# Down projection of the MLP computed token-major, with the residual folded into its PSUM group and the final transpose stage removed

A Trainium2 kernel in raw Bass, reviewed for correctness before it was run.

## The reference

~~~python
import numpy as np
import jax
import jax.numpy as jnp
def _softmax(x, axis=-1):
    return jax.nn.softmax(x, axis=axis)
def _gelu(x):
    return jax.nn.gelu(x, approximate=True)
def _silu(x):
    return jax.nn.silu(x)
def _sigmoid(x):
    return jax.nn.sigmoid(x)
def _layernorm(x, axis=-1, eps=1e-05):
    m = jnp.mean(x, axis=axis, keepdims=True)
    v = jnp.var(x, axis=axis, keepdims=True)
    return (x - m) / jnp.sqrt(v + eps)
def _scatter_add(tgt, idx, src, axis=0):
    return tgt.at[idx].add(src)
def _segment_sum(src, seg, n):
    return jax.ops.segment_sum(src, seg, n)
kernel_name = 'mk_cond_seq_d1_seqx_r8_645b6c'
def setup_inputs(seed: int=0):
    np.random.seed(seed)
    _w = jnp.asarray
    def _rec_inputs():
        import jax
        import jax.numpy as jnp
        _rk = jax.random.key(seed)
        x = -0.0002928 + 1 * jax.random.normal(jax.random.fold_in(_rk, 1), (32, 128, 128), jnp.float32)
        _lenS = 128 - jax.random.randint(jax.random.fold_in(_rk, 7), (32,), 0, max(1, 128 // 4) + 1, jnp.int32)
        _lenS2 = 128 - jax.random.randint(jax.random.fold_in(_rk, 8), (32,), 0, max(1, 128 // 4) + 1, jnp.int32)
        fside_BxSxS_0 = -1.39393e-06 + 0.999914 * jax.random.normal(jax.random.fold_in(_rk, 11), (32, 128, 128), jnp.float32)
        cond_1024 = 0.0132156 + 1.00766 * jax.random.normal(jax.random.fold_in(_rk, 12), (32, 128), jnp.float32)
        _validS = jnp.arange(128)[None, :] < _lenS[:, None]
        _validS2 = jnp.arange(128)[None, :] < _lenS2[:, None]
        _causal = jnp.tril(jnp.ones((128, 128), dtype=bool))
        mask_BxS_bk0 = jnp.logical_not(jnp.broadcast_to(_validS[:, :], (32, 128)))
        return (x, fside_BxSxS_0, cond_1024, mask_BxS_bk0)
    x, fside_BxSxS_0, cond_1024, mask_BxS_bk0 = _rec_inputs()
    def _L0_cond_setup():
        import math
        import jax, jax.numpy as jnp
        import numpy as np
        B, S, L = (4, 128, 128)
        D, H = (128, 16)
        HD = D // H
        HIDDEN = 4 * D
        ROPE_BASE = 10000.0
        EPS = 1e-06
        def rmsnorm(x, w):
            return x * jax.lax.rsqrt(jnp.mean(x * x, axis=-1, keepdims=True) + EPS) * w
        def safe_key_padding_mask(mask):
            all_pad = jnp.all(mask, axis=-1, keepdims=True)
            return jnp.where(all_pad, False, mask)
        def split_heads(x):
            b, t, _ = x.shape
            return x.reshape(b, t, H, HD).transpose(0, 2, 1, 3)
        def merge_heads(x):
            b, _, t, _ = x.shape
            return x.transpose(0, 2, 1, 3).reshape(b, t, H * HD)
        def apply_rope(x):
            t = x.shape[-2]
            pos = jnp.arange(t, dtype=jnp.float32)[:, None]
            freqs = jnp.exp(jnp.arange(0, HD, 2, dtype=jnp.float32) * (-math.log(ROPE_BASE) / HD))
            ang = pos * freqs[None, :]
            sin = jnp.sin(ang).astype(x.dtype)
            cos = jnp.cos(ang).astype(x.dtype)
            even, odd = (x[..., 0::2], x[..., 1::2])
            rot = jnp.stack((even * cos - odd * sin, even * sin + odd * cos), axis=-1)
            return rot.reshape(x.shape)
        def masked_attn(q, k, v, valid_keys):
            scores = jnp.einsum('bhqd,bhkd->bhqk', q, k) / math.sqrt(HD)
            scores = jnp.where(valid_keys[:, None, None, :], scores, jnp.finfo(scores.dtype).min)
            return jnp.einsum('bhqk,bhkd->bhqd', jax.nn.softmax(scores, axis=-1), v)
        key = jax.random.key(seed)
        ks = jax.random.split(key, 30)
        sc = 0.02
        n = lambda k, shp: jax.random.normal(k, shp, jnp.float32)
        inp = {'tokens': n(ks[0], (B, S, D)), 'seq_tokens': n(ks[1], (B, L, D)), 'modulation': n(ks[2], (B, D)), 'attn_norm_w': jnp.ones((D,), jnp.float32), 'qkv_w': n(ks[3], (3 * D, D)) * sc, 'qkv_b': jnp.zeros((3 * D,), jnp.float32), 'out_w': n(ks[4], (D, D)) * sc, 'out_b': jnp.zeros((D,), jnp.float32), 'film_w': n(ks[5], (2 * D, D)) * sc, 'film_b': jnp.zeros((2 * D,), jnp.float32), 'sq_norm_w': jnp.ones((D,), jnp.float32), 's_norm_w': jnp.ones((D,), jnp.float32), 'mha_in_w': n(ks[6], (3 * D, D)) * sc, 'mha_in_b': jnp.zeros((3 * D,), jnp.float32), 'mha_out_w': n(ks[7], (D, D)) * sc, 'mha_out_b': jnp.zeros((D,), jnp.float32), 'gate_w': n(ks[8], (D, 2 * D)) * sc, 'gate_b': jnp.zeros((D,), jnp.float32), 'ffn_norm_w': jnp.ones((D,), jnp.float32), 'gu_w': n(ks[9], (2 * HIDDEN, D)) * sc, 'gu_b': jnp.zeros((2 * HIDDEN,), jnp.float32), 'down_w': n(ks[10], (D, HIDDEN)) * sc, 'down_b': jnp.zeros((D,), jnp.float32), 'padding_mask': jax.random.bernoulli(ks[11], 0.1, (B, S)), 'seq_mask': jax.random.bernoulli(ks[12], 0.1, (B, L))}
        return inp
    _L0_cond_all = _L0_cond_setup()
    _L0_cond_in = {k: v for k, v in _L0_cond_all.items() if k in ('attn_norm_w', 'qkv_w', 'qkv_b', 'out_w', 'out_b', 'film_w', 'film_b', 'sq_norm_w', 's_norm_w', 'mha_in_w', 'mha_in_b', 'mha_out_w', 'mha_out_b', 'gate_w', 'gate_b', 'ffn_norm_w', 'gu_w', 'gu_b', 'down_w', 'down_b')}
    del _L0_cond_all
    return {'x': x, 'fside_BxSxS_0': fside_BxSxS_0, 'cond_1024': cond_1024, 'mask_BxS_bk0': mask_BxS_bk0, 'L0_cond_attn_norm_w': _L0_cond_in['attn_norm_w'], 'L0_cond_qkv_w': _L0_cond_in['qkv_w'], 'L0_cond_qkv_b': _L0_cond_in['qkv_b'], 'L0_cond_out_w': _L0_cond_in['out_w'], 'L0_cond_out_b': _L0_cond_in['out_b'], 'L0_cond_film_w': _L0_cond_in['film_w'], 'L0_cond_film_b': _L0_cond_in['film_b'], 'L0_cond_sq_norm_w': _L0_cond_in['sq_norm_w'], 'L0_cond_s_norm_w': _L0_cond_in['s_norm_w'], 'L0_cond_mha_in_w': _L0_cond_in['mha_in_w'], 'L0_cond_mha_in_b': _L0_cond_in['mha_in_b'], 'L0_cond_mha_out_w': _L0_cond_in['mha_out_w'], 'L0_cond_mha_out_b': _L0_cond_in['mha_out_b'], 'L0_cond_gate_w': _L0_cond_in['gate_w'], 'L0_cond_gate_b': _L0_cond_in['gate_b'], 'L0_cond_ffn_norm_w': _L0_cond_in['ffn_norm_w'], 'L0_cond_gu_w': _L0_cond_in['gu_w'], 'L0_cond_gu_b': _L0_cond_in['gu_b'], 'L0_cond_down_w': _L0_cond_in['down_w'], 'L0_cond_down_b': _L0_cond_in['down_b']}
def reference(x, fside_BxSxS_0, cond_1024, mask_BxS_bk0, L0_cond_attn_norm_w, L0_cond_qkv_w, L0_cond_qkv_b, L0_cond_out_w, L0_cond_out_b, L0_cond_film_w, L0_cond_film_b, L0_cond_sq_norm_w, L0_cond_s_norm_w, L0_cond_mha_in_w, L0_cond_mha_in_b, L0_cond_mha_out_w, L0_cond_mha_out_b, L0_cond_gate_w, L0_cond_gate_b, L0_cond_ffn_norm_w, L0_cond_gu_w, L0_cond_gu_b, L0_cond_down_w, L0_cond_down_b):
    import jax
    import jax.numpy as jnp
    def _L0_cond_ref(tokens, seq_tokens, modulation, attn_norm_w, qkv_w, qkv_b, out_w, out_b, film_w, film_b, sq_norm_w, s_norm_w, mha_in_w, mha_in_b, mha_out_w, mha_out_b, gate_w, gate_b, ffn_norm_w, gu_w, gu_b, down_w, down_b, padding_mask, seq_mask):
        import math
        import jax, jax.numpy as jnp
        import numpy as np
        B, S, L = (4, 128, 128)
        D, H = (128, 16)
        HD = D // H
        HIDDEN = 4 * D
        ROPE_BASE = 10000.0
        EPS = 1e-06
        def rmsnorm(x, w):
            return x * jax.lax.rsqrt(jnp.mean(x * x, axis=-1, keepdims=True) + EPS) * w
        def safe_key_padding_mask(mask):
            all_pad = jnp.all(mask, axis=-1, keepdims=True)
            return jnp.where(all_pad, False, mask)
        def split_heads(x):
            b, t, _ = x.shape
            return x.reshape(b, t, H, HD).transpose(0, 2, 1, 3)
        def merge_heads(x):
            b, _, t, _ = x.shape
            return x.transpose(0, 2, 1, 3).reshape(b, t, H * HD)
        def apply_rope(x):
            t = x.shape[-2]
            pos = jnp.arange(t, dtype=jnp.float32)[:, None]
            freqs = jnp.exp(jnp.arange(0, HD, 2, dtype=jnp.float32) * (-math.log(ROPE_BASE) / HD))
            ang = pos * freqs[None, :]
            sin = jnp.sin(ang).astype(x.dtype)
            cos = jnp.cos(ang).astype(x.dtype)
            even, odd = (x[..., 0::2], x[..., 1::2])
            rot = jnp.stack((even * cos - odd * sin, even * sin + odd * cos), axis=-1)
            return rot.reshape(x.shape)
        def masked_attn(q, k, v, valid_keys):
            scores = jnp.einsum('bhqd,bhkd->bhqk', q, k) / math.sqrt(HD)
            scores = jnp.where(valid_keys[:, None, None, :], scores, jnp.finfo(scores.dtype).min)
            return jnp.einsum('bhqk,bhkd->bhqd', jax.nn.softmax(scores, axis=-1), v)
        x = rmsnorm(tokens, attn_norm_w)
        scale, shift = jnp.split(modulation @ film_w.T + film_b, 2, axis=-1)
        x = x * (1.0 + 0.1 * jnp.tanh(scale))[:, None, :] + shift[:, None, :]
        q, k, v = jnp.split(x @ qkv_w.T + qkv_b, 3, axis=-1)
        q, k, v = (split_heads(q), split_heads(k), split_heads(v))
        q, k = (apply_rope(q), apply_rope(k))
        valid = ~safe_key_padding_mask(padding_mask)
        tokens = tokens + merge_heads(masked_attn(q, k, v, valid)) @ out_w.T + out_b
        query = rmsnorm(tokens, sq_norm_w)
        src = rmsnorm(seq_tokens, s_norm_w)
        wq, wk, wv = jnp.split(mha_in_w, 3, axis=0)
        bq, bk, bv = jnp.split(mha_in_b, 3, axis=0)
        cq = split_heads(query @ wq.T + bq)
        ck = split_heads(src @ wk.T + bk)
        cv = split_heads(src @ wv.T + bv)
        svalid = ~safe_key_padding_mask(seq_mask)
        attended = merge_heads(masked_attn(cq, ck, cv, svalid)) @ mha_out_w.T + mha_out_b
        valid_rows = jnp.any(~seq_mask, axis=1).astype(attended.dtype)[:, None, None]
        update = attended * valid_rows
        gate = jax.nn.sigmoid(jnp.concatenate([tokens, update], axis=-1) @ gate_w.T + gate_b)
        tokens = tokens + gate * update
        h = rmsnorm(tokens, ffn_norm_w)
        g, val = jnp.split(h @ gu_w.T + gu_b, 2, axis=-1)
        return tokens + jax.nn.silu(g) * val @ down_w.T + down_b
    x = _L0_cond_ref(x, fside_BxSxS_0, cond_1024, L0_cond_attn_norm_w, L0_cond_qkv_w, L0_cond_qkv_b, L0_cond_out_w, L0_cond_out_b, L0_cond_film_w, L0_cond_film_b, L0_cond_sq_norm_w, L0_cond_s_norm_w, L0_cond_mha_in_w, L0_cond_mha_in_b, L0_cond_mha_out_w, L0_cond_mha_out_b, L0_cond_gate_w, L0_cond_gate_b, L0_cond_ffn_norm_w, L0_cond_gu_w, L0_cond_gu_b, L0_cond_down_w, L0_cond_down_b, mask_BxS_bk0, mask_BxS_bk0)
    return x
_drawn_inputs = setup_inputs
def setup_inputs(seed=0):
    import zlib
    import numpy as np
    out = dict(_drawn_inputs(seed))
    spreads = {'L0_cond_attn_norm_w': (1.0, 0.6),
     'L0_cond_qkv_b': (0.0, 0.358),
     'L0_cond_out_b': (0.0, 0.1),
     'L0_cond_film_b': (0.0, 0.8),
     'L0_cond_sq_norm_w': (1.0, 0.6),
     'L0_cond_s_norm_w': (1.0, 0.6),
     'L0_cond_mha_in_b': (0.0, 0.786),
     'L0_cond_mha_out_b': (0.0, 0.1),
     'L0_cond_gate_b': (0.0, 0.8),
     'L0_cond_ffn_norm_w': (1.0, 0.6),
     'L0_cond_gu_b': (0.0, 0.8),
     'L0_cond_down_b': (0.0, 0.1)}
    factors = {'fside_BxSxS_0': 8.0,
     'cond_1024': 5.229,
     'L0_cond_qkv_w': 4.299,
     'L0_cond_film_w': 4.972,
     'L0_cond_mha_in_w': 8.0,
     'L0_cond_mha_out_w': 4.862,
     'L0_cond_gate_w': 8.0,
     'L0_cond_gu_w': 3.762,
     'L0_cond_down_w': 3.687}
    for name, (base, spread) in spreads.items():
        noise = np.random.default_rng([zlib.crc32(name.encode()), seed]).standard_normal(out[name].shape)
        drawn = base * np.exp(spread * noise) if base else spread * noise
        out[name] = jnp.asarray(drawn.astype(out[name].dtype))
    for name, factor in factors.items():
        out[name] = (out[name] * factor).astype(out[name].dtype)
    return out
~~~

## The kernel before

This version passed the check below.

Parts that the change does not touch are left out, as marked.

~~~python
import math
from contextlib import ExitStack
import concourse.bass as bass
from concourse import mybir
F32 = mybir.dt.float32
BF16 = mybir.dt.bfloat16
U8 = mybir.dt.uint8
ALU = mybir.AluOpType
ACT = mybir.ActivationFunctionType
AX = mybir.AxisListType
B, S, D = 32, 128, 128
H = 16
HD = D // H
HID = 4 * D
NG = 4
G = B // NG
T = NG * S
QH = 4
NQ = H // QH
EPS = 1e-6
SCALE = 1.0 / math.sqrt(HD)
MASKED = -1.0e38
PARTS = 3
PRODUCTS = PARTS * PARTS
R_MASK = PRODUCTS * HD
R_MAX = R_MASK + 1
TOPS = 2
R_END = R_MAX + TOPS
SELF, CROSS = 0, 1
ORDER = ((SELF, 0), (SELF, 1), (SELF, 2), (SELF, 3), (CROSS, 0), (SELF, 4), (CROSS, 1), (SELF, 5), (CROSS, 2),
         (SELF, 6), (CROSS, 3), (SELF, 7), (CROSS, 4), (CROSS, 5), (CROSS, 6), (CROSS, 7))
PHASES = len(ORDER)
UNITS = PHASES * NG
PAIRS = UNITS // 2
POS = {one: p for p, one in enumerate(ORDER)}
LEAD = 4
SETS = 3
BANKS = 7
FIRST, LAST = -3 * 16, (PHASES + 3) * 16
# ... lines 40 to 51 left out
def top_time(m):
    return 8 * m - (7 if m == 0 else 5)
def mlp(g):
    if g < 4:
        at = ((28, 33, 41, 47), (32, 35, 43, 51), (33, 37, 45, 52), (55, 56))
    else:
        m = {4: 28, 5: 23, 6: 23, 7: 18}[g]
        at = ((m, m + 2, m + 4, m + 6), (m + 1, m + 3, m + 5, m + 7), (m + 2, m + 4, m + 6, m + 8), (m + 9, m + 10))
    return tuple(tuple(after(g) + k for k in one) for one in at)
def post(g, step):
    early, late, last = {"mo": (7, 7, 6), "update": (8, 8, 7), "gate": (13, 10, 9), "tanh": (14, 11, 10),
                         "residual": (15, 12, 11), "square": (18, 13, 12), "sums": (20, 15, 13),
                         "mean": (21, 16, 14), "root": (22, 17, 15), "turn": (24, 20, 16), "normed": (25, 21, 17)}[step]
    return after(g) + (early if g < 5 else late if g < 7 else last)
W_Q, W_K, W_V, W_OUT, W_FILM, W_CQ, W_CK, W_CV, W_MO, W_GATE, W_GU, W_DOWN = 0, 1, 2, 3, 4, 6, 7, 8, 9, 10, 12, 20
N_W = 24
C_ANW, C_FB, C_QB, C_KB, C_CQB, C_CKB, C_SWAPPED = 0, 1, 3, 4, 5, 6, 7
N_C = 9
L_SNW, L_SQW, L_FNW, L_OB, L_MOB, L_GB, L_GUB, L_DB = 0, 1, 2, 3, 4, 5, 6, 14
N_L = 15
def wait(eng, sem, value):
    if value > 0:
        eng.wait_ge(sem, value)
def build(nc, x, side, cond, mask, anw, qkv_w, qkv_b, out_w, out_b, film_w, film_b, sqw, snw, in_w, in_b,
          mo_w, mo_b, gate_w, gate_b, fnw, gu_w, gu_b, down_w, down_b, cos_t, sin_t, ident_t, out):
    with ExitStack() as ctx:
        def sb(name, shape, dt=F32):
            return ctx.enter_context(nc.sbuf_tensor(name, shape, dt))
        def sem(name):
            return ctx.enter_context(nc.semaphore(name))
        mask_dram = nc.dram_tensor("mask_rows", (B * S,), BF16, kind="Internal").ap()
        w_t = sb("w_t", [D, N_W, D])
        col = sb("col", [D, 10])
        late = sb("late", [D, 16])
        half_gate_b = sb("half_gate_b", [D, 1])
        half_g_b = sb("half_g_b", [D, 4])
        v_bias = [sb(f"v_bias{p}", [S, D]) for p in (SELF, CROSS)]
        cos = sb("cos", [D, S])
        sin = sb("sin", [D, S])
        ident = sb("ident", [128, 128])
        ident_b = sb("ident_b", [128, 128], BF16)
        mean_w = sb("mean_w", [D, 32])
        cond_t = sb("cond_t", [D, B])
        film_th = sb("film_th", [D, B])
        film_mul = sb("film_mul", [D, B])
        film_add = sb("film_add", [D, B])
        valid = sb("valid", [D, B])
# ... lines 99 to 146 left out
        valid_b = spare[0:B, 768:896]
        padded = spare[0:B, 896:897]
        some_valid = spare[0:B, 897:898]
        mask_rows = spare[0:B, 960:1024].bitcast(BF16)
        mask_u8 = spare[0:B, 1024:1056].bitcast(U8)
        ones_row = spare[0:TOPS, 1088:1088 + T // 2].bitcast(BF16)
        def bank(name):
            return ctx.enter_context(nc.psum_tensor(name, [128, 512], F32))
        ps_a = [bank("ps_a0"), bank("ps_a1")]
        ps_b = [bank("ps_b0"), bank("ps_b1")]
        ps_o = bank("ps_o")
        ps_g = [bank(f"ps_g{k}") for k in range(BANKS - 4)] + ps_a + ps_b
        ident_in, tables_in, cond_in, mask_loaded, heads_in, early_in, late_in, v_bias_in = (
            sem("ident_in"), sem("tables_in"), sem("cond_in"), sem("mask_loaded"), sem("heads_in"), sem("early_in"),
            sem("late_in"), sem("v_bias_in"))
        w_qkv_in, w_film_in, w_in_in, w_late_in = sem("w_qkv_in"), sem("w_film_in"), sem("w_in_in"), sem("w_late_in")
        consts_set, eye_set, ones_set, pads_set, mask_step, mask_stored, heads_ordered = (
            sem("consts_set"), sem("eye_set"), sem("ones_set"), sem("pads_set"), sem("mask_step"), sem("mask_stored"),
            sem("heads_ordered"))
        w_turned, w_ordered, w_copied = sem("w_turned"), sem("w_ordered"), sem("w_copied")
        film_set, halves_set = sem("film_set"), sem("halves_set")
        ones_in = sem("ones_in")
        mask_in = [sem(f"mask_in{i}") for i in range(SETS)]
        x_loaded, s_loaded, squared, x_mean, s_mean, x_root, s_root, x_normed, s_normed = (
            sem("x_loaded"), sem("s_loaded"), sem("squared"), sem("x_mean"), sem("s_mean"),
            sem("x_root"), sem("s_root"), sem("x_normed"), sem("s_normed"))
        sin_set = [sem("q_sin_set"), sem("k_sin_set")]
# ... lines 174 to 197 left out
        def taken(eng, key):
            k, _, left = held_at[key]
            eng.wait_ge(emptied[k], left)
        def taken_sem(key):
            return emptied[held_at[key][0]]
        def stacks_in(eng, r, p):
# ... lines 204 to 226 left out
        def _(pe):
# ... lines 228 to 302 left out
            def weigh(n):
# ... lines 304 to 310 left out
                for r in range(2):
                    for j in range(2):
                        for c in range(4):
                            h = 4 * c + 2 * r + j
                            at = 26 * h - 8 * j
                            mm = pe.matmul(
# ... lines 317 to 320 left out
                                start=(j == 0), stop=(j == 1))
                mm.then_inc(pv_done, 1)
            def out_product(g, t):
                pe.wait_ge(att_set, 2 * POS[SELF, g] + 2)
# ... lines 325 to 327 left out
                for b in range(NG):
                    mm = pe.matmul(to[:, b * S:(b + 1) * S], x_in[:, b, :], ident[:, :], start=False, stop=b == NG - 1)
                mm.then_inc(done, 1)
            def column_means(key, t, squares):
                to, done = take(key, t, 2)
                for u in range(4):
                    mm = pe.matmul(to[32 * u:32 * u + 32, 0:S], mean_w[:, :],
                                   squares.rearrange("d (b u t) -> d u b t", b=NG, u=4)[:, u], start=True, stop=True)
                mm.then_inc(done, 1)
            def turn_factors(key, t, r, ready, g):
                pe.wait_ge(ready, g + 1)
                to, done = take(key, t, 2)
                for b in range(NG):
                    mm = pe.transpose(to[:, b * S:(b + 1) * S], r[:, b:b + 1].to_broadcast([S, 128]), ident[:, :])
                mm.then_inc(done, 1)
            def gate_product(g, t):
                taken(pe, ("mo", g))
                to, done = take(("gate", g), t, 2)
                pe.matmul(to[:, :], w_t[:, W_GATE, :], t1[g % 4][:, :], start=True, stop=False)
                pe.matmul(to[:, :], w_t[:, W_GATE + 1, :], upd[:, :], start=False, stop=True).then_inc(done, 1)
            def gate_unit(g, j, t):
                to, done = take(("g", g, j), t, 3, 2)
                pe.matmul(to[:, :], w_t[:, W_GU + j, :], norm3[:, :], start=True, stop=True).then_inc(done, 1)
            def value_unit(g, j, t):
                dense(("val", g, j), t, mlp(g)[2][j] - t + 1, w_t[:, W_GU + 4 + j, :], norm3[:, :])
            down_to = {}
            def down_half(g, half, t):
                if half == 0:
                    down_to[g] = take(("down", g), t, mlp(g)[3][1] + 2 - t)
                to, done = down_to[g]
                for j in (2 * half, 2 * half + 1):
                    taken(pe, ("val", g, j))
                    mm = pe.matmul(to[:, :], w_t[:, W_DOWN + j, :], hid[:, j, :], start=(j == 0), stop=(j == 3))
                if half == 1:
                    mm.then_inc(done, 1)
            pe.wait_ge(ident_in, 16)
            pe.wait_ge(w_film_in, 16)
            pe.wait_ge(w_qkv_in, 16)
            turn_weights(w_raw[:, 0:4, :], ps_a[1], w_turned)
            pe.wait_ge(cond_in, 16)
            pe.wait_ge(early_in, 32)
            pe.wait_ge(heads_ordered, 4)
            to, done = take("cond", FIRST, 0, 2)
            pe.transpose(to[:, 0:B], cond_sb, ident[0:B, 0:B])
            pe.transpose(to[:, 128:131], early_raw, ident[0:3, 0:3])
            pe.transpose(to[:, 131:135], head_bias, ident[0:4, 0:4])
            pe.transpose(to[:, 135:137], swapped_bias, ident[0:2, 0:2]).then_inc(done, 1)
            pe.wait_ge(w_copied, 1)
            pe.wait_ge(mask_step, 5)
# ... lines 377 to 379 left out
            pe.matmul(to[:, B:2 * B], w_t[:, W_FILM + 1, :], cond_t[:, :], start=True, stop=True)
            pe.matmul(to[:, 2 * B:3 * B], valid_b, ident[0:B, 0:B], start=True, stop=True).then_inc(done, 1)
            def late_weights(n, t):
                pe.wait_ge(w_late_in, 16 * 5)
                to, done = take(("weights", n), t, 2)
                turn_weights(late_w_raw[:, (0, 3, 7, 11)[n]:(3, 7, 11, 15)[n], :], to, done)
            for t in range(FIRST, LAST):
# ... lines 387 to 404 left out
                for g in range(G):
# ... lines 406 to 446 left out
                    if t == post(g, "turn"):
                        turn_factors(("r3", g), t, r3, root3_set, g)
                    for j in range(4):
                        if t == gates[j]:
                            if j == 0:
                                taken(pe, ("r3", g))
                            gate_unit(g, j, t)
                        if t == vals[j]:
                            value_unit(g, j, t)
                    for half in range(2):
                        if t == downs[half]:
                            down_half(g, half, t)
                    if t == downs[1] + 3:
                        taken(pe, ("down", g))
                        turn_tokens(("y", g), t, 2, by_batch(t2[g % 2][:, :]))
                if t == s_prep(0) + 8:
                    pe.wait_ge(w_in_in, 16 * 2)
                    turn_weights(w_raw[:, 4:8, :], ps_a[0], w_turned)
                    to, done = take("cv_weights", t, 3)
                    turn_weights(w_raw[:, 8:9, :], to, done)
                for k in range(4):
                    if t == (0, 3, 5, 8)[k]:
                        late_weights(k, t)
                if t == 9:
                    pe.wait_ge(late_in, 16 * 8)
                    to, done = take("late", t, 2)
                    pe.transpose(to[:, 0:N_L], late_raw, ident[0:N_L, 0:N_L]).then_inc(done, 1)
        @block.sync
        def _(sp):
            def load_x(n):
                _, ph, g = x_users[n]
                if n:
                    full_in(sp, (("xm", "out")[x_users[n - 1][1]], x_users[n - 1][2]))
                sp.dma_start(x_in[:, :, :], x[g * NG:(g + 1) * NG, :, :].rearrange("b t d -> t b d")
                             ).then_inc(x_loaded, 16)
            def load_side(g):
                if g:
# ... lines 484 to 486 left out
            def weights(raw, at, src, done):
                sp.dma_start(raw[:, at:at + src.shape[1], :], src).then_inc(done, 16)
            def bias_rows(at, src):
                n = src.shape[0] // D
                sp.dma_start(late_raw[at:at + n, :], src.rearrange("(n p) -> n p", p=D)).then_inc(late_in, 16)
            load_x(0)
            sp.dma_start(ident[:, :], ident_t).then_inc(ident_in, 16)
            weights(w_raw, 0, film_w.rearrange("(n o) i -> o n i", o=D), w_film_in)
            weights(w_raw, 2, qkv_w.rearrange("(n o) i -> o n i", o=D), w_qkv_in)
            for tile, src, other in ((sin, sin_t, 1), (cos, cos_t, 0)):
                for two in range(2):
                    sp.dma_start(tile[64 * two:64 * two + 64, :],
                                 src.rearrange("(m two h) s -> two m h s", two=2, h=H)[two ^ other]
                                 ).then_inc(tables_in, 16)
            sp.wait_ge(mask_step, 4)
            sp.dma_start(mask_dram.rearrange("(b s) -> b s", s=S), mask_rows).then_inc(mask_stored, 16)
            sp.wait_ge(ones_set, 1)
            for i in range(SETS):
                sp.dma_start(st[0][i][R_MASK:R_MASK + 1, :, :],
                             ones_row[0:1, :].unsqueeze(1).to_broadcast([1, H, T])).then_inc(ones_in, 16)
                sp.dma_start(st[1][i][R_MAX:R_END, :, :],
                             ones_row[:, :].unsqueeze(1).to_broadcast([TOPS, H, T])).then_inc(ones_in, 16)
            for ph, src in ((SELF, qkv_b), (CROSS, in_b)):
                sp.dma_start(v_bias[ph][:, :], src[2 * D:3 * D].rearrange("(o n) -> o n", o=1).to_broadcast([S, D])
                             ).then_inc(v_bias_in, 16)
            sp.wait_ge(mask_stored, 16)
            def late_loads():
                weights(late_w_raw, 0, mo_w.unsqueeze(1), w_late_in)
                weights(late_w_raw, 1, gate_w.rearrange("o (n i) -> o n i", i=D), w_late_in)
                weights(late_w_raw, 3, gu_w[0:HID, :].rearrange("(n o) i -> o n i", o=D), w_late_in)
                weights(late_w_raw, 7, gu_w[HID:2 * HID, :].rearrange("(n o) i -> o n i", o=D), w_late_in)
                weights(late_w_raw, 11, down_w.rearrange("o (n i) -> o n i", i=D), w_late_in)
            def late_biases():
                for c, src in ((L_SNW, snw), (L_SQW, sqw), (L_FNW, fnw), (L_OB, out_b), (L_MOB, mo_b), (L_GB, gate_b),
                               (L_GUB, gu_b), (L_DB, down_b)):
                    bias_rows(c, src)
                load_side(0)
            def mask_row(p):
                wait(sp, b_done, 4 * NG * (p - 2))
                sp.dma_start(st[1][p % SETS][R_MASK:R_MASK + 1, :, :],
                             mask_dram[ORDER[p][1] * T:(ORDER[p][1] + 1) * T].rearrange("(o s) -> o s", o=1)
                             .unsqueeze(1).to_broadcast([1, H, T])).then_inc(mask_in[p % SETS], 16)
            def swap(r, g):
                sp.wait_ge(sin_set[r], g - 3)
                if r == 1:
                    wait(sp, gate_mul, sum(post(e, "residual") < s_prep(g) + 9 for e in range(G)))
                for two in range(2):
                    sp.dma_start(swap_to[r][64 * two:64 * two + 64, :], sined(r, POS[SELF, g])[64 - 64 * two:128 - 64 * two, :]
                                 ).then_inc(swapped[r], 16)
            def stack(r, o, p):
                sp.wait_ge((hi_set, mid_set, lo_set)[o][r], p + 1)
                for other in range(PARTS):
                    product = PARTS * o + other if r == 0 else PARTS * other + o
                    sp.dma_start(st[r][p % SETS][product:R_MASK:PRODUCTS, :, :], parts(r, p)[:, o, :]
                                 ).then_inc(stacked[r][p % 2], 16)
            def store(g):
                taken(sp, ("y", g))
                sp.dma_start(out[g * NG:(g + 1) * NG, :, :].rearrange("b t d -> t b d"), by_batch(t2[g % 2][:, :])
                             ).then_inc(stored[g % 2], 16)
            for t in range(FIRST, LAST):
                n, q = divmod(t, 4)
                if t % 16 == 0 and 0 <= t // 16 + 2 < PHASES:
                    mask_row(t // 16 + 2)
                for k in range(1, 2 * G):
                    if t == x_users[k - 1][0] + 1:
                        load_x(k)
                for g in range(G):
                    if g and t == ck_prep(g - 1) + 1:
                        load_side(g)
# ... lines 556 to 558 left out
                    if g >= 4 and t == s_prep(g) + 9:
                        swap(1, g)
                    for o in range(PARTS):
                        if t == s_prep(g) + (11, 14, 15)[o]:
                            stack(0, o, sp_at)
                        if t == s_prep(g) + (13, 15, 16)[o]:
                            if g > 1 or o == 0:
                                stack(1, o, sp_at)
                        if t == ck_prep(g) + (8, 10, 11)[o]:
                            stack(1, o, cp_at)
                        if t == cq_prep(g) + (11, 14, 15)[o]:
                            stack(0, o, cp_at)
                    if t == mlp(g)[3][1] + 5:
                        store(g)
                if t == s_prep(0) + 2:
                    weights(w_raw, 5, out_w.unsqueeze(1), w_in_in)
                    weights(w_raw, 6, in_w.rearrange("(n o) i -> o n i", o=D), w_in_in)
                if t == -3:
                    late_loads()
                if t == 2:
                    late_biases()
            for k in range(2):
                sp.wait_ge(stored[k], 16 * G // 2)
        @block.gpsimd
        def _(pool):
# ... lines 584 to 675 left out
        def _(act):
# ... lines 677 to 720 left out
            def keep_full(key, r, c, p):
                to = full_in(act, key)
                wait(act, lo_set[r], p)
                act.activation(full[r][:, :], to[:, :], ACT.Identity, bias=col[:, c:c + 1]
                               ).then_inc(taken_sem(key), 1)
            def keep_hi(r, p):
                parts_free(act, r, p)
                if p == 1:
                    act.wait_ge(ones_in, 16 * 2 * SETS)
                    act.wait_ge(mask_stored, 16)
                act.activation(parts(r, p)[:, 0, :], full[r][:, :], ACT.Copy).then_inc(hi_set[r], 1)
            def keep_mid(r, p):
                act.wait_ge(rest_set[r], p + 1)
                act.activation(parts(r, p)[:, 1, :], full[r][:, :], ACT.Copy).then_inc(mid_set[r], 1)
            def stack_k(o, p):
                act.wait_ge((hi_set, mid_set, lo_set)[o][1], p + 1)
# ... lines 737 to 739 left out
            def keep_top(m):
                src = full_in(act, ("top", m))
                wait(act, top_in[m % 2], 16 * (m // 2))
                act.activation(top_t[:, m % 2, :], src[:, :].bitcast(BF16)[0:TOPS * H, 0:2 * S], ACT.Copy
                               ).then_inc(taken_sem(("top", m)), 1)
            def top_rows(m):
                p, pair = divmod(m, 2)
# ... lines 747 to 755 left out
            def gate(g):
                to = full_in(act, ("gate", g))
                act.activation(gate_th[:, :], to[:, :], ACT.Tanh, scale=0.5, bias=half_gate_b[:, :]
                               ).then_inc(taken_sem(("gate", g)), 1)
            def gated_unit(g, j):
                to = full_in(act, ("g", g, j))
                if g < 4:
                    th, scale, bias = unit_th, 1.0, late[:, L_GUB + j:L_GUB + j + 1]
                    wait(act, g_mul, 4 * g + j)
                else:
                    th, scale, bias = last_th[j % 2], 0.5, half_g_b[:, j:j + 1]
                    wait(act, g_mul, 4 * g + j - (j > 0))
                    full_in(act, ("v", POS[SELF, 7]))
                if g and j == 0:
                    full_in(act, ("down", g - 1))
                act.activation(th[:, :], to[:, :], ACT.Tanh, scale=0.5, bias=half_g_b[:, j:j + 1]
                               ).then_inc(taken_sem(("g", g, j)), 1)
                act.activation(hid[:, j, :], to[:, :], ACT.Identity, scale=scale, bias=bias
                               ).then_inc(taken_sem(("g", g, j)), 1)
            def keep_y(g):
                src = full_in(act, ("y", g))
                act.activation(t2[g % 2][:, :], src[:, :], ACT.Copy).then_inc(taken_sem(("y", g)), 1)
            def square2(g):
                src = full_in(act, ("out", g))
                if g:
                    full_in(act, ("cq", g - 1))
                act.activation(norm2[:, :], src[:, :], ACT.Square, bias=late[:, L_OB:L_OB + 1]
                               ).then_inc(taken_sem(("out", g)), 1)
            def square3(g):
                act.wait_ge(t2_set, g + 1)
                act.activation(gate_th[:, :], t2[g % 2][:, :], ACT.Square).then_inc(sq3_set, 1)
            def keep_weights(n, src, lo, hi):
                act.wait_ge(w_turned, n)
                act.activation(w_t[:, lo:hi, :], src, ACT.Copy).then_inc(w_copied, 1)
            def keep_late_weights(key, lo, hi):
                src = full_in(act, key)
                act.activation(w_t[:, lo:hi, :], four(src)[:, 0:hi - lo, :], ACT.Copy).then_inc(taken_sem(key), 1)
            def four(ps):
                return ps[:, :].rearrange("i (n o) -> i n o", n=4)
# ... lines 795 to 797 left out
            src = full_in(act, "cond")
            act.activation(cond_t[:, :], src[:, 0:B], ACT.Copy).then_inc(taken_sem("cond"), 1)
            act.activation(col[:, 0:N_C], src[:, 128:128 + N_C], ACT.Copy).then_inc(taken_sem("cond"), 1)
            src = full_in(act, "film")
            taken(act, "cond")
            act.activation(film_th[:, :], src[:, 0:B], ACT.Tanh, bias=col[:, C_FB:C_FB + 1]
                           ).then_inc(taken_sem("film"), 1)
            act.wait_ge(film_set, 2)
            taken(act, "film")
            for t in range(FIRST, LAST):
# ... lines 808 to 816 left out
                for g in range(G):
# ... lines 818 to 850 left out
                    if t == cq_prep(g) + 10:
                        taken(act, ("cq", g))
                        keep_hi(0, cp_at)
                    if t == cq_prep(g) + 13:
                        keep_mid(0, cp_at)
                    if t == post(g, "tanh"):
                        gate(g)
                    if t == post(g, "square"):
                        square3(g)
                    for j in range(4):
                        if t == mlp(g)[0][j] + 1:
                            gated_unit(g, j)
                    if t == mlp(g)[3][1] + 4:
                        keep_y(g)
                if t == s_prep(0) + 8:
                    keep_weights(2, four(ps_a[0])[:, 0:2, :], W_V, W_V + 2)
                    keep_late_weights("cv_weights", W_CV, W_CV + 1)
                for o in (1, 2):
                    for p in range(2):
                        if t == s_prep(p) + (0, 14, 16)[o]:
                            stack_k(o, p)
                for k in range(4):
                    if t == (0, 3, 5, 8)[k] + 1:
                        keep_late_weights(("weights", k), (W_MO, W_GU, W_GU + 4, W_DOWN)[k],
                                          (W_MO + 3, W_GU + 4, W_GU + 8, W_DOWN + 4)[k])
                if t == 10:
                    src = full_in(act, "late")
                    act.activation(late[:, 0:N_L], src[:, 0:N_L], ACT.Copy).then_inc(taken_sem("late"), 1)
                    taken(act, "late")
                if t == 16:
                    act.wait_ge(halves_set, 2)
        @block.vector
        def _(dve):
            means_taken, pairs_divided = [0], [0]
            def means_x(g):
                dve.wait_ge(squared, squared_at[SELF, g])
                wait(dve, x_root, g)
                dve.tensor_scalar(x_ms[:, :], x_ss[:, :], 1.0 / D, EPS, ALU.mult, ALU.add).then_inc(x_mean, 1)
            def norm_x(g):
                dve.wait_ge(x_root, g + 1)
                dve.tensor_tensor(x_in[:, :, :], x_in[:, :, :], x_r[:, :].unsqueeze(2).to_broadcast([S, NG, D]), ALU.mult
                                  ).then_inc(x_normed, 1)
            def means_side(g):
                dve.wait_ge(squared, squared_at[CROSS, g])
                wait(dve, s_root, g)
                dve.tensor_scalar(s_ms[:, :], s_ss[:, :], 1.0 / D, EPS, ALU.mult, ALU.add).then_inc(s_mean, 1)
            def rope(r, g, which):
                key, p = ("qk"[r], g), POS[SELF, g]
# ... lines 899 to 901 left out
                if which == 0 and g < 4:
# ... lines 903 to 905 left out
                    dve.scalar_tensor_tensor(by_batch(sined(r, p)), by_batch(src[:, :]), col[:, c:c + 1], table,
                                             ALU.add, ALU.mult).then_inc(taken_sem(key), 1)
                elif which == 0:
                    parts_free(dve, r, p)
                    dve.scalar_tensor_tensor(by_batch(sined(r, p)), by_batch(src[:, :]), col[:, c:c + 1], table,
                                             ALU.add, ALU.mult).then_inc(sin_set[r], 1)
                else:
                    wait(dve, lo_set[r], p)
                    dve.scalar_tensor_tensor(by_batch(full[r][:, :]), by_batch(src[:, :]), col[:, c:c + 1], table,
                                             ALU.add, ALU.mult).then_inc(taken_sem(key), 1)
            def keep_v(p):
                src = full_in(dve, ("v", p))
# ... lines 918 to 944 left out
            def divide_pair(m):
# ... lines 946 to 951 left out
                dve.tensor_tensor(
                    quotient[:, :].rearrange("p (n j d) -> p n j d", j=2, d=HD),
                    turned[:, :].rearrange("p (n c) -> p n c", c=32)[:, :, 0:16].rearrange("p n (j d) -> p n j d", j=2),
                    inverse[:, :, :].unsqueeze(3).to_broadcast([128, 16, 2, HD]), ALU.mult).then_inc(quotient_set, 1)
                dve.wait_ge(quotient_set, m + 1)
                if pair == 0 and ((ph == SELF and g >= 3) or (ph == CROSS and g >= 1)):
# ... lines 958 to 960 left out
            def mean_of(key, ms):
                src = full_in(dve, key)
                wait(dve, att_set, pairs_divided[0])
                wait(dve, mean_set, means_taken[0])
                dve.transpose(quotient[:, 0:S], src[:, 0:S]).then_inc(taken_sem(key), 1)
                taken(dve, key)
                means_taken[0] += 1
                assert mean_rank(key) == means_taken[0]
                dve.tensor_scalar(ms[:, :], quotient[:, 0:S].rearrange("p (b c) -> p b c", c=32)[:, :, 0], EPS, None,
                                  ALU.add).then_inc(mean_set, 1)
            def normed2(g):
                src = full_in(dve, ("r2", g))
                taken(dve, ("out", g))
                dve.scalar_tensor_tensor(norm2[:, :], t1[g % 4][:, :], late[:, L_SQW:L_SQW + 1], src[:, :], ALU.mult,
                                         ALU.mult).then_inc(taken_sem(("r2", g)), 1)
            def normed3(g):
                src = full_in(dve, ("r3", g))
                if g:
                    full_in(dve, ("val", g - 1, 3))
                dve.scalar_tensor_tensor(norm3[:, :], t2[g % 2][:, :], late[:, L_FNW:L_FNW + 1], src[:, :], ALU.mult,
                                         ALU.mult).then_inc(taken_sem(("r3", g)), 1)
            def update(g):
                src = full_in(dve, ("mo", g))
# ... lines 984 to 986 left out
                dve.scalar_tensor_tensor(by_batch(upd[:, :]), by_batch(src[:, :]), late[:, L_MOB:L_MOB + 1], keep,
                                         ALU.add, ALU.mult).then_inc(taken_sem(("mo", g)), 1)
            def residual2(g):
                taken(dve, ("gate", g))
# ... lines 991 to 993 left out
                wait(dve, stored[g % 2], 16 * (g // 2))
                dve.scalar_tensor_tensor(t2[g % 2][:, :], gate_th[:, :], 0.5, t1[g % 4][:, :], ALU.mult, ALU.add
                                         ).then_inc(t2_set, 1)
            def hidden(g, j):
                if g >= 4:
                    taken(dve, ("g", g, j))
                    dve.scalar_tensor_tensor(hid[:, j, :], last_th[j % 2][:, :], 1.0, hid[:, j, :], ALU.add, ALU.mult
                                             ).then_inc(g_mul, 1)
                src = full_in(dve, ("val", g, j))
                dve.wait_ge(g_mul, 4 * g + j + 1)
                dve.scalar_tensor_tensor(hid[:, j, :], src[:, :], late[:, L_GUB + 4 + j:L_GUB + 5 + j],
                                         hid[:, j, :], ALU.add, ALU.mult).then_inc(taken_sem(("val", g, j)), 1)
            def residual3(g):
                src = full_in(dve, ("down", g))
                dve.scalar_tensor_tensor(t2[g % 2][:, :], src[:, :], late[:, L_DB:L_DB + 1], t2[g % 2][:, :], ALU.add,
                                         ALU.add).then_inc(taken_sem(("down", g)), 1)
            dve.memset(mean_w[:, :], 1.0 / D).then_inc(consts_set, 1)
            dve.memset(minus_half[:, :], -0.5).then_inc(consts_set, 1)
            dve.wait_ge(mask_loaded, 16)
            dve.tensor_copy(mask_f, mask_u8).then_inc(mask_step, 1)
            dve.wait_ge(mask_step, 1)
            dve.tensor_reduce(padded, mask_f, AX.X, ALU.min).then_inc(mask_step, 1)
            dve.wait_ge(mask_step, 2)
            dve.tensor_scalar(some_valid, padded, -1.0, 1.0, ALU.mult, ALU.add).then_inc(mask_step, 1)
            dve.wait_ge(mask_step, 3)
            dve.tensor_scalar(mask_rows, mask_f, some_valid, MASKED, ALU.mult, ALU.mult).then_inc(mask_step, 1)
            dve.tensor_scalar(valid_b, mask_f, 0.0, some_valid, ALU.mult, ALU.add).then_inc(mask_step, 1)
            dve.wait_ge(heads_in, 16 * 4)
            for two in range(2):
                dve.tensor_copy(
                    head_bias.rearrange("r (two m h) -> r two m h", two=2, h=H)[:, two, :, :],
                    head_raw.rearrange("r (h m two) -> r two m h", two=2, h=H)[:, two, :, :]).then_inc(heads_ordered, 1)
            for two in range(2):
# ... lines 1027 to 1029 left out
                ).then_inc(heads_ordered, 1)
            dve.wait_ge(ident_in, 16)
            dve.tensor_copy(ident_b[:, :], ident[:, :]).then_inc(eye_set, 1)
            def order_heads(n, src, at):
                dve.wait_ge(w_copied, n)
# ... lines 1035 to 1040 left out
            src = full_in(dve, "film")
            dve.wait_ge(taken_sem("film"), held_at["film"][2] - 2)
            dve.tensor_scalar(film_th[:, :], film_th[:, :], 0.1, 1.0, ALU.mult, ALU.add).then_inc(film_set, 1)
            dve.wait_ge(film_set, 1)
            dve.tensor_scalar(film_mul[:, :], film_th[:, :], col[:, C_ANW:C_ANW + 1], None, ALU.mult
                              ).then_inc(film_set, 1)
            dve.tensor_scalar(film_add[:, :], src[:, B:2 * B], col[:, C_FB + 1:C_FB + 2], None, ALU.add
                              ).then_inc(taken_sem("film"), 1)
            dve.tensor_copy(valid[:, :], src[:, 2 * B:3 * B]).then_inc(taken_sem("film"), 1)
            taken(dve, "film")
            dve.wait_ge(pads_set, 7)
            dve.wait_ge(tables_in, 16 * 4)
            for t in range(FIRST, LAST):
                n, q = divmod(t, 4)
# ... lines 1055 to 1065 left out
                for g in range(G):
# ... lines 1067 to 1080 left out
                    if t == post(g, "update"):
                        update(g)
                    if g >= 5 and t == post(g, "residual"):
                        residual2(g)
                    if t == post(g, "mean"):
                        mean_of(("ss3", g), ms3)
                    if t == post(g, "normed"):
                        normed3(g)
                    for j in range(4):
                        if t == mlp(g)[2][j]:
                            hidden(g, j)
                    if t == mlp(g)[3][1] + 1:
                        residual3(g)
                if t == s_prep(0) + 10:
                    order_heads(2, ps_a[0][:, 2 * D:4 * D], W_CQ)
                    dve.wait_ge(v_bias_in, 32)
                if t == 12:
                    taken(dve, "late")
                    dve.tensor_scalar(half_gate_b[:, :], late[:, L_GB:L_GB + 1], 0.5, None, ALU.mult
                                      ).then_inc(halves_set, 1)
                    dve.tensor_scalar(half_g_b[:, :], late[:, L_GUB:L_GUB + 4], 0.5, None, ALU.mult
                                      ).then_inc(halves_set, 1)
_INS = ['x', 'fside_BxSxS_0', 'cond_1024', 'mask_BxS_bk0', 'L0_cond_attn_norm_w', 'L0_cond_qkv_w',
        'L0_cond_qkv_b', 'L0_cond_out_w', 'L0_cond_out_b', 'L0_cond_film_w', 'L0_cond_film_b',
        'L0_cond_sq_norm_w', 'L0_cond_s_norm_w', 'L0_cond_mha_in_w', 'L0_cond_mha_in_b', 'L0_cond_mha_out_w',
        'L0_cond_mha_out_b', 'L0_cond_gate_w', 'L0_cond_gate_b', 'L0_cond_ffn_norm_w', 'L0_cond_gu_w',
        'L0_cond_gu_b', 'L0_cond_down_w', 'L0_cond_down_b']
def rope_tables():
# ... lines 1109 to 1113 left out
    sin_rows = np.repeat(np.sin(angles), 2, axis=0) * np.tile(sign, HD // 2)[:, None]
    return (np.ascontiguousarray(np.repeat(cos_rows, H, axis=0), np.float32),
            np.ascontiguousarray(np.repeat(sin_rows, H, axis=0), np.float32))
def kernel(**inputs):
# ... lines 1118 to 1122 left out
    def given(name, a):
        arrays[name] = a
        args.append(nc.dram_tensor(name, a.shape, mybir.dt.from_np(a.dtype), kind="ExternalInput").ap())
# ... lines 1126 to 1132 left out
    args.append(nc.dram_tensor("out", (B, S, D), F32, kind="ExternalOutput").ap())
# ... lines 1134 to 1137 left out
~~~

## The change

The last MLP product is produced directly in the layout of the output, so the separate turn of the finished tokens and its ScalarE copy disappear. `down_half` first transposes the residual `t2` into the PSUM bank, then accumulates `hid` as stationary operand against `w_t[:, W_DOWN + j, :]` as moving operand. VectorE then adds a `down_bias` row that was broadcast over all partitions at load, and writes token-major `t2`. The store follows three slots earlier, freeing PSUM and ScalarE time.

~~~diff
--- before.py
+++ after.py
@@ -66,10 +66,10 @@
 W_Q, W_K, W_V, W_OUT, W_FILM, W_CQ, W_CK, W_CV, W_MO, W_GATE, W_GU, W_DOWN = 0, 1, 2, 3, 4, 6, 7, 8, 9, 10, 12, 20
 N_W = 24
 C_ANW, C_FB, C_QB, C_KB, C_CQB, C_CKB, C_SWAPPED = 0, 1, 3, 4, 5, 6, 7
 N_C = 9
-L_SNW, L_SQW, L_FNW, L_OB, L_MOB, L_GB, L_GUB, L_DB = 0, 1, 2, 3, 4, 5, 6, 14
-N_L = 15
+L_SNW, L_SQW, L_FNW, L_OB, L_MOB, L_GB, L_GUB = 0, 1, 2, 3, 4, 5, 6
+N_L = 14
 def wait(eng, sem, value):
     if value > 0:
         eng.wait_ge(sem, value)
 def build(nc, x, side, cond, mask, anw, qkv_w, qkv_b, out_w, out_b, film_w, film_b, sqw, snw, in_w, in_b,
@@ -82,8 +82,9 @@
         mask_dram = nc.dram_tensor("mask_rows", (B * S,), BF16, kind="Internal").ap()
         w_t = sb("w_t", [D, N_W, D])
         col = sb("col", [D, 10])
         late = sb("late", [D, 16])
+        down_bias = sb("down_bias", [S, D])
         half_gate_b = sb("half_gate_b", [D, 1])
         half_g_b = sb("half_g_b", [D, 4])
         v_bias = [sb(f"v_bias{p}", [S, D]) for p in (SELF, CROSS)]
         cos = sb("cos", [D, S])
@@ -155,11 +156,11 @@
         ps_a = [bank("ps_a0"), bank("ps_a1")]
         ps_b = [bank("ps_b0"), bank("ps_b1")]
         ps_o = bank("ps_o")
         ps_g = [bank(f"ps_g{k}") for k in range(BANKS - 4)] + ps_a + ps_b
-        ident_in, tables_in, cond_in, mask_loaded, heads_in, early_in, late_in, v_bias_in = (
+        ident_in, tables_in, cond_in, mask_loaded, heads_in, early_in, late_in, v_bias_in, down_bias_in = (
             sem("ident_in"), sem("tables_in"), sem("cond_in"), sem("mask_loaded"), sem("heads_in"), sem("early_in"),
-            sem("late_in"), sem("v_bias_in"))
+            sem("late_in"), sem("v_bias_in"), sem("down_bias_in"))
         w_qkv_in, w_film_in, w_in_in, w_late_in = sem("w_qkv_in"), sem("w_film_in"), sem("w_in_in"), sem("w_late_in")
         consts_set, eye_set, ones_set, pads_set, mask_step, mask_stored, heads_ordered = (
             sem("consts_set"), sem("eye_set"), sem("ones_set"), sem("pads_set"), sem("mask_step"), sem("mask_stored"),
             sem("heads_ordered"))
@@ -353,12 +354,17 @@
             down_to = {}
             def down_half(g, half, t):
                 if half == 0:
                     down_to[g] = take(("down", g), t, mlp(g)[3][1] + 2 - t)
+                    for b in range(NG):
+                        pe.matmul(down_to[g][0][:, b * D:(b + 1) * D], t2[g % 2][:, b * S:(b + 1) * S], ident[:, :],
+                                  is_transpose=True, start=b == 0, stop=False)
                 to, done = down_to[g]
                 for j in (2 * half, 2 * half + 1):
                     taken(pe, ("val", g, j))
-                    mm = pe.matmul(to[:, :], w_t[:, W_DOWN + j, :], hid[:, j, :], start=(j == 0), stop=(j == 3))
+                    for b in range(NG):
+                        mm = pe.matmul(to[:, b * D:(b + 1) * D], hid[:, j, b * S:(b + 1) * S], w_t[:, W_DOWN + j, :],
+                                       start=False, stop=j == 3 and b == NG - 1)
                 if half == 1:
                     mm.then_inc(done, 1)
             pe.wait_ge(ident_in, 16)
             pe.wait_ge(w_film_in, 16)
@@ -455,11 +461,8 @@
                             value_unit(g, j, t)
                     for half in range(2):
                         if t == downs[half]:
                             down_half(g, half, t)
-                    if t == downs[1] + 3:
-                        taken(pe, ("down", g))
-                        turn_tokens(("y", g), t, 2, by_batch(t2[g % 2][:, :]))
                 if t == s_prep(0) + 8:
                     pe.wait_ge(w_in_in, 16 * 2)
                     turn_weights(w_raw[:, 4:8, :], ps_a[0], w_turned)
                     to, done = take("cv_weights", t, 3)
@@ -467,9 +470,9 @@
                 for k in range(4):
                     if t == (0, 3, 5, 8)[k]:
                         late_weights(k, t)
                 if t == 9:
-                    pe.wait_ge(late_in, 16 * 8)
+                    pe.wait_ge(late_in, 16 * 7)
                     to, done = take("late", t, 2)
                     pe.transpose(to[:, 0:N_L], late_raw, ident[0:N_L, 0:N_L]).then_inc(done, 1)
         @block.sync
         def _(sp):
@@ -517,10 +520,12 @@
                 weights(late_w_raw, 7, gu_w[HID:2 * HID, :].rearrange("(n o) i -> o n i", o=D), w_late_in)
                 weights(late_w_raw, 11, down_w.rearrange("o (n i) -> o n i", i=D), w_late_in)
             def late_biases():
                 for c, src in ((L_SNW, snw), (L_SQW, sqw), (L_FNW, fnw), (L_OB, out_b), (L_MOB, mo_b), (L_GB, gate_b),
-                               (L_GUB, gu_b), (L_DB, down_b)):
+                               (L_GUB, gu_b)):
                     bias_rows(c, src)
+                sp.dma_start(down_bias[:, :], down_b.rearrange("(o n) -> o n", o=1).to_broadcast([S, D])
+                             ).then_inc(down_bias_in, 16)
                 load_side(0)
             def mask_row(p):
                 wait(sp, b_done, 4 * NG * (p - 2))
                 sp.dma_start(st[1][p % SETS][R_MASK:R_MASK + 1, :, :],
@@ -539,9 +544,9 @@
                     product = PARTS * o + other if r == 0 else PARTS * other + o
                     sp.dma_start(st[r][p % SETS][product:R_MASK:PRODUCTS, :, :], parts(r, p)[:, o, :]
                                  ).then_inc(stacked[r][p % 2], 16)
             def store(g):
-                taken(sp, ("y", g))
+                taken(sp, ("down", g))
                 sp.dma_start(out[g * NG:(g + 1) * NG, :, :].rearrange("b t d -> t b d"), by_batch(t2[g % 2][:, :])
                              ).then_inc(stored[g % 2], 16)
             for t in range(FIRST, LAST):
                 n, q = divmod(t, 4)
@@ -567,9 +572,9 @@
                         if t == ck_prep(g) + (8, 10, 11)[o]:
                             stack(1, o, cp_at)
                         if t == cq_prep(g) + (11, 14, 15)[o]:
                             stack(0, o, cp_at)
-                    if t == mlp(g)[3][1] + 5:
+                    if t == mlp(g)[3][1] + 2:
                         store(g)
                 if t == s_prep(0) + 2:
                     weights(w_raw, 5, out_w.unsqueeze(1), w_in_in)
                     weights(w_raw, 6, in_w.rearrange("(n o) i -> o n i", o=D), w_in_in)
@@ -771,11 +776,8 @@
                 act.activation(th[:, :], to[:, :], ACT.Tanh, scale=0.5, bias=half_g_b[:, j:j + 1]
                                ).then_inc(taken_sem(("g", g, j)), 1)
                 act.activation(hid[:, j, :], to[:, :], ACT.Identity, scale=scale, bias=bias
                                ).then_inc(taken_sem(("g", g, j)), 1)
-            def keep_y(g):
-                src = full_in(act, ("y", g))
-                act.activation(t2[g % 2][:, :], src[:, :], ACT.Copy).then_inc(taken_sem(("y", g)), 1)
             def square2(g):
                 src = full_in(act, ("out", g))
                 if g:
                     full_in(act, ("cq", g - 1))
@@ -859,10 +861,8 @@
                         square3(g)
                     for j in range(4):
                         if t == mlp(g)[0][j] + 1:
                             gated_unit(g, j)
-                    if t == mlp(g)[3][1] + 4:
-                        keep_y(g)
                 if t == s_prep(0) + 8:
                     keep_weights(2, four(ps_a[0])[:, 0:2, :], W_V, W_V + 2)
                     keep_late_weights("cv_weights", W_CV, W_CV + 1)
                 for o in (1, 2):
@@ -1002,12 +1002,15 @@
                 src = full_in(dve, ("val", g, j))
                 dve.wait_ge(g_mul, 4 * g + j + 1)
                 dve.scalar_tensor_tensor(hid[:, j, :], src[:, :], late[:, L_GUB + 4 + j:L_GUB + 5 + j],
                                          hid[:, j, :], ALU.add, ALU.mult).then_inc(taken_sem(("val", g, j)), 1)
-            def residual3(g):
+            def add_down_bias(g):
                 src = full_in(dve, ("down", g))
-                dve.scalar_tensor_tensor(t2[g % 2][:, :], src[:, :], late[:, L_DB:L_DB + 1], t2[g % 2][:, :], ALU.add,
-                                         ALU.add).then_inc(taken_sem(("down", g)), 1)
+                if g == 0:
+                    dve.wait_ge(down_bias_in, 16)
+                dve.tensor_tensor(by_batch(t2[g % 2][:, :]), by_batch(src[:, :]),
+                                  down_bias[:, :].unsqueeze(1).to_broadcast([S, NG, D]), ALU.add
+                                  ).then_inc(taken_sem(("down", g)), 1)
             dve.memset(mean_w[:, :], 1.0 / D).then_inc(consts_set, 1)
             dve.memset(minus_half[:, :], -0.5).then_inc(consts_set, 1)
             dve.wait_ge(mask_loaded, 16)
             dve.tensor_copy(mask_f, mask_u8).then_inc(mask_step, 1)
@@ -1089,9 +1092,9 @@
                     for j in range(4):
                         if t == mlp(g)[2][j]:
                             hidden(g, j)
                     if t == mlp(g)[3][1] + 1:
-                        residual3(g)
+                        add_down_bias(g)
                 if t == s_prep(0) + 10:
                     order_heads(2, ps_a[0][:, 2 * D:4 * D], W_CQ)
                     dve.wait_ge(v_bias_in, 32)
                 if t == 12:
~~~

## The check

The check is the build for the chip, then a run in the instruction-level simulator with its race detector on. The run must end, and the outputs must be finite and agree with the reference within bounds. The ways it can end:

A. it passes
B. a data race: two accesses to the same memory (SBUF, PSUM or DRAM) that nothing orders, a PSUM bank conflict among them
C. a semaphore race: a wait that different increments can meet, or an increment or clear that is not ordered with a wait and can change what the wait sees
D. deadlock or hang: instructions wait on each other for ever, whether the build finds the cycle, the simulator stops, or the run times out
E. NaN or inf turns up in an output or on the way
F. wrong values: finite, but they differ from the reference by more than the check allows
G. a read of memory that was never written or still holds another tile's data, or an access out of bounds
H. the build refuses the kernel: no space, an operand or instruction that the hardware rules do not allow, or a check of the builder such as low-precision accumulation
I. the chip stops the program with an error

## The review, before the run

**Accumulation in the `down` bank (least trust).** The group opens with four fp32 transposes, `is_transpose=True, start=b == 0, stop=False`. It continues with 16 matmuls, all `start=False`.
- The b=0 transpose clears the written-bits of the whole 2 KiB bank on all four quadrants and fills columns 0–127.
- The transposes b=1..3 find clear bits and overwrite columns 128–511. After that every column's bit must be set, so that the `hid` products add.
- The Trainium skill's PSUM page says that a 1- or 2-byte transpose never accumulates and clears the bank's bits, but that an fp32 transpose does set its bits. `t2` takes `sb`'s F32 default and the bank is F32, so the sequence holds.
- If transposes were treated alike whatever their width, the residual would be lost. That is the main route to F. A builder objection to `is_transpose` with `stop=False` is a small route to H.

**Layout.** The old product was `w_t[:, W_DOWN + j, :]` as lhsT against `hid[:, j, :]`, so `w_t` is [hidden, out]. With `hid[:, j, b*S:(b+1)*S]` as lhsT the result is [token, out], 128×128 per batch. Four batches make 512 fp32 columns, exactly one bank. The transpose of `t2[:, b*S:(b+1)*S]` is also [token, feature]. `store` already used `by_batch(t2)` with `"b t d -> t b d"`, and that still matches.

**PE reading `t2` early, with no wait of its own.** `residual2` increments `t2_set`. `square3` waits `t2_set, g + 1` and increments `sq3_set`. The means, root and turn chain follows, and `normed3` ends it. PE waits `taken(pe, ("r3", g))` before `gate_unit(g, 0)`, well before `down_half`. The read is ordered transitively.

**`t2` overwritten in place.** `add_down_bias` waits `full_in(dve, ("down", g))`. That is incremented by the last matmul of half 1, after the transposes in PE order. The ACT and DVE reads of the old `t2` lie earlier on the same chain.

**Store and reuse of `t2`.** `store` waits `taken(sp, ("down", g))`, which `add_down_bias` raises. `residual2` waits `stored[g % 2]` at `16 * (g // 2)`, which counts the earlier stores of that parity. The final wait is 64 per parity, from four stores each.

**`hid` reuse.** `gated_unit` still waits `full_in(act, ("down", g - 1))` before its first write, and `done` still comes once, on j=3, b=3.

**Bank bookkeeping.** `("down", g)` keeps one reader and one increment, and its hold ends at `mlp(g)[3][1] + 2` with the reader at +1. Dropping `("y", g)` only frees slots. All visible users of that key are removed: PE turn, ACT copy, SP wait.

**SP order.** The store sits at `downs[1] + 2` and waits for DVE work at `downs[1] + 1`. Nothing visible at or before that DVE slot needs an SP DMA issued later, so there is no cycle.

**Late biases.** Seven DMAs now raise `late_in`, and PE waits `16 * 7`. Rows are six single ones plus eight of `gu_b`, so `N_L = 14`. The remaining `late` columns keep their indices. The definition of `late_raw` is not shown; a literal 15 rows there would clash with `ident[0:N_L, 0:N_L]`, though the transpose is written in terms of `N_L`.

**`down_bias`.** It has its own tile and its own semaphore, one DMA of 16. DVE waits for 16 at g=0 and every later use follows in order. The `[S, NG, D]` broadcast matches `by_batch` of output and source. Only one operand is in PSUM, which VectorE allows.

**Space.** The new tile costs 512 bytes per partition. Staging buffers carved from `spare` hint that SBUF is used carefully, and the total cannot be counted from the lines shown.

**Numerics.** The transpose carries fp32 values, products accumulate in fp32, and the bias is added per feature along the free dimension. The sum is the same as before.

Chances: A 0.77, B 0.04, C 0.01, D 0.02, E 0.01, F 0.05, G 0.02, H 0.07, I 0.01.

Forecast: A

## The result

The version passed the check. It also gave the right result on a Trainium2 chip.

## Which parts matter

Each of these was run through the same check:

- the change without its part at lines 360 to 471 (from `mm = pe.matmul(to[:, :], w_t[:, W_DOWN + j, :], hid[:, j, :], start=(j`) of the kernel before: deadlocked ("DeadlockException: Deadlock detected! / simulate(): machine quiescent with 17 timeline(s) still parked — deadlock: /   core 0 I-391: parked on SemWait { wait: SyncWait { sync_type: semaphore, id: 106, ant_name: Some("late_in"), wait_mode: sem_ge_imm, wait_value: Some(128), wait_reg: None }, receive_overhead_ns: 12 }")

## Why

**The PSUM group that carries residual and product together.** The transposes are issued with `is_transpose=True, start=b == 0, stop=False`. The one with b=0 clears the written-bits of the bank on all four quadrants and fills columns 0–127. The other three fill columns 128–511 without clearing anything.

All 16 products follow with `start=False`, so they add onto the residual. This needs the transposes to leave the bits set. The Trainium skill's page "PSUM — Partial Sum Buffer" reports that for fp32 transposes; 1- and 2-byte transposes clear bits and never accumulate. `t2` takes the F32 default of `sb`, and `bank` allocates F32.

On the chip, two small slips would give wrong values. Neither was run.
- Keeping `start=(j == 0)` inside the new batch loop: each j=0 product would clear the whole bank's bits and overwrite its own residual. After the b=3 product only columns 384–511 would have bits set, so the j=1 products of batches 0–2 would also overwrite their j=0 sums.
- `start=True` on every transpose: only the last batch's bits would survive, so the first products of batches 0–2 would replace their residuals.

**The earlier read of `t2` on TensorE.** `down_half` has no wait for `t2` itself. The order comes from `taken(pe, ("r3", g))`, which stands before `gate_unit(g, 0)`. `normed3` raises that semaphore at the end of the chain that starts at `t2_set`.

In `mlp`, the first gate slot precedes the first down slot for every group: offset 28 against 55 for g < 4, and m against m+9 after that. TensorE has therefore passed the wait before it transposes.

**The overwrite in place.** `add_down_bias` rewrites `t2` in token-major order after `full_in(dve, ("down", g))`. The only increment sits on the last product of half 1, behind the transposes in TensorE's order. Signalling after half 0 would have let VectorE write before j=2 and j=3 were added (not run).

**The store and the next user.** `store` now waits on `taken(sp, ("down", g))`, which `add_down_bias` raises. `residual2` waits `stored[g % 2]` at `16 * (g // 2)`, so group 2 waits for the store of group 0. `gated_unit` still waits `full_in(act, ("down", g - 1))` before it refills `hid`.

**The bias count.** `late_biases` now calls `bias_rows` seven times, which gives 7 × 16 = 112 on `late_in`. The eighth load goes to `down_bias` and raises `down_bias_in`.

The run with a part left out decides this place. It kept the old TensorE line `pe.wait_ge(late_in, 16 * 8)`. In code order, SP issues the seven loads in its loop at t == 2, and TensorE waits in its own loop at t == 9. The tool reported `late_in` with `wait_value: Some(128)`: TensorE waited for 16 counts that no printed line of SP raises any more. With `16 * 7` the wait is met exactly.

**Layout and bias.** `hid` as stationary operand against `w_t` as moving operand gives [token, out], which matches the transposed residual. The bias now varies along the free dimension, so a per-partition column of `late` could no longer serve. `down_bias`, broadcast over partitions at load, does.

**Not settled.** The left-out part also held the product rewrite and the removal of the `("y", g)` turn on TensorE, but that run stopped on `late_in`, so it says nothing about the accumulation. No run isolates the transposes, the `start` flags or the earlier store. The bodies of `take` and `full_in` are not printed, so the bank assignment rests on the pass alone.

## On a chip

A simulator pass leaves open whether the silicon's written-bits after fp32 transposes behave as modelled, and whether its race detector sees every clash of two engines in one bank and quadrant as the silicon does. The first rests on the measurement of fp32 transposes cited under Why. Here the version also gave the right result on a Trainium2 chip.

## The review in hindsight

The review was right. The deciding step was its separation of transposes by width: "an fp32 transpose does set its bits", joined to the check that both `t2` and the bank are F32. That closed the main route to wrong values.

The review also counted the bias loads: "Seven DMAs now raise `late_in`, and PE waits `16 * 7`". The run with a part left out shows that this count mattered, because the old value of 128 hung the program. The review gave the count a line among the safe items and did not say what a mismatch would do. A wait above the total raised would have been a deadlock; with the count right, the 0.02 it gave to a deadlock agrees with the pass.

The transitive order for `t2` through `taken(pe, ("r3", g))` agrees with the printed lines and the pass, though some links between `t2_set` and `normed3`, such as the wait on `sq3_set` and the raising of `root3_set`, are not printed. The sentence "Dropping `("y", g)` only frees slots" could not be checked against the body of `take`; the pass agrees with it.

## What to carry to other kernels

When one load moves from a shared semaphore to its own, recount every wait on the old semaphore: a wait left at the old total hangs, as the run with 128 against seven loads of 16 showed. When a transpose opens a PSUM group that later matmuls add to, check that its elements are 4 bytes wide and that, within the group, only the first instruction to write a given bank and quadrant has the start flag. The Trainium skill's PSUM page says that narrower transposes never accumulate and that each start clears the bits of the whole bank on the quadrants written.
